# Layer 0 attention: query-side score units issued together with key-side score matmuls from opposite row halves, in pairs

A Trainium2 kernel in raw Bass, reviewed for correctness before it was run.

## The reference

~~~python
import numpy as np
import jax
import jax.numpy as jnp
def _softmax(x, axis=-1):
    return jax.nn.softmax(x, axis=axis)
def _gelu(x):
    return jax.nn.gelu(x, approximate=True)
def _silu(x):
    return jax.nn.silu(x)
def _sigmoid(x):
    return jax.nn.sigmoid(x)
def _layernorm(x, axis=-1, eps=1e-05):
    m = jnp.mean(x, axis=axis, keepdims=True)
    v = jnp.var(x, axis=axis, keepdims=True)
    return (x - m) / jnp.sqrt(v + eps)
def _scatter_add(tgt, idx, src, axis=0):
    return tgt.at[idx].add(src)
def _segment_sum(src, seg, n):
    return jax.ops.segment_sum(src, seg, n)
kernel_name = 'mk_recurrent_d2_jaxref_r8_2ba5a2'
def setup_inputs(seed: int=0):
    np.random.seed(seed)
    _w = jnp.asarray
    def _L0_attn_setup():
        import jax, jax.numpy as jnp
        import numpy as np
        EMB = 128
        HEADS = 16
        HEAD_DIM = EMB // HEADS
        MAX_LEN = 125
        key = jax.random.key(seed)
        ks = jax.random.split(key, 11)
        s = 0.02
        x = jax.random.normal(ks[0], (4, 128, EMB), dtype=jnp.float32)
        Wq = jax.random.normal(ks[1], (EMB, EMB), dtype=jnp.float32) * s
        bq = jnp.zeros((EMB,), dtype=jnp.float32)
        Wk = jax.random.normal(ks[2], (EMB, EMB), dtype=jnp.float32) * s
        bk = jnp.zeros((EMB,), dtype=jnp.float32)
        Wv = jax.random.normal(ks[3], (EMB, EMB), dtype=jnp.float32) * s
        bv = jnp.zeros((EMB,), dtype=jnp.float32)
        Wp = jax.random.normal(ks[4], (EMB, EMB), dtype=jnp.float32) * s
        bp = jnp.zeros((EMB,), dtype=jnp.float32)
        bias_table = jax.random.normal(ks[5], (2 * MAX_LEN - 1, HEADS), dtype=jnp.float32) * 0.02
        temperature = jnp.ones((1,), dtype=jnp.float32)
        return {'x': x, 'Wq': Wq, 'bq': bq, 'Wk': Wk, 'bk': bk, 'Wv': Wv, 'bv': bv, 'Wp': Wp, 'bp': bp, 'bias_table': bias_table, 'temperature': temperature}
    _L0_attn_in = _L0_attn_setup()
    def _L0_ffn_setup():
        import jax, jax.numpy as jnp
        import numpy as np
        B, S, DIM = (2, 256, 128)
        HID = 256
        E, NSH, TOPK = (8, 2, 2)
        def _ffn(x, w1, w2, w3):
            return jax.nn.silu(x @ w1.T) * (x @ w3.T) @ w2.T
        key = jax.random.key(seed)
        ks = jax.random.split(key, 8)
        sc = 0.02
        return {'x': jax.random.normal(ks[0], (B, S, DIM), jnp.float32), 'router_w': jax.random.normal(ks[1], (E, DIM), jnp.float32) * sc, 'expert_bias': jnp.zeros((E,), jnp.float32), 'w1': jax.random.normal(ks[2], (E, HID, DIM), jnp.float32) * sc, 'w3': jax.random.normal(ks[3], (E, HID, DIM), jnp.float32) * sc, 'w2': jax.random.normal(ks[4], (E, DIM, HID), jnp.float32) * sc, 'sw1': jax.random.normal(ks[5], (NSH, HID, DIM), jnp.float32) * sc, 'sw3': jax.random.normal(ks[6], (NSH, HID, DIM), jnp.float32) * sc, 'sw2': jax.random.normal(ks[7], (NSH, DIM, HID), jnp.float32) * sc}
    _L0_ffn_in = _L0_ffn_setup()
    def _L1_attn_setup():
        import jax, jax.numpy as jnp
        import numpy as np
        D_MODEL = 128
        NUM_HEADS = 16
        B, S = (1, 512)
        key = jax.random.key(seed)
        kx, kq, kk, kv, ko = jax.random.split(key, 5)
        std = (1.0 / D_MODEL) ** 0.5
        def trunc(k):
            return std * jax.random.truncated_normal(k, -3.0, 3.0, (D_MODEL, D_MODEL), dtype=jnp.float32)
        return {'x': jax.random.normal(kx, (B, S, D_MODEL), dtype=jnp.float32), 'W_Q': trunc(kq), 'W_K': trunc(kk), 'W_V': trunc(kv), 'W_O': trunc(ko)}
    _L1_attn_in = _L1_attn_setup()
    def _L1_ffn_setup():
        import jax, jax.numpy as jnp
        import numpy as np
        B, T, C = (4, 256, 128)
        H = 128
        E_ATT = 8
        E_MOE = 8
        I = 128
        MIN_ATT = 2
        MIN_MOE = 2
        EPS_LN = 1e-05
        def _normalize(x, axis):
            n = jnp.linalg.norm(x, axis=axis, keepdims=True)
            return x / jnp.maximum(n, 1e-12)
        def _layernorm(x, w, b):
            m = jnp.mean(x, axis=-1, keepdims=True)
            v = jnp.mean(jnp.square(x - m), axis=-1, keepdims=True)
            return (x - m) / jnp.sqrt(v + EPS_LN) * w + b
        def _gating(flat_hs, sim, gates, min_experts):
            logits = _normalize(flat_hs, -1) @ _normalize(sim, 0) - jax.nn.sigmoid(gates)
            gated = jax.nn.relu(logits)
            mask = (gated > 0).astype(gated.dtype)
            inactive = jnp.sum(mask, axis=1) == 0
            _, idx = jax.lax.top_k(logits, min_experts)
            onehot = jnp.sum(jax.nn.one_hot(idx, logits.shape[-1], dtype=gated.dtype), axis=1)
            put = inactive[:, None] & (onehot > 0)
            mask = jnp.where(put, 1.0, mask)
            masked = jnp.where(mask > 0, gated, -jnp.inf)
            return jax.nn.softmax(masked, axis=-1)
        key = jax.random.key(seed)
        ks = jax.random.split(key, 12)
        d = {}
        d['x'] = jax.random.normal(ks[0], (B, T, C), dtype=jnp.float32)
        d['ln1_w'] = jnp.ones((C,), jnp.float32)
        d['ln1_b'] = jnp.zeros((C,), jnp.float32)
        d['ln2_w'] = jnp.ones((C,), jnp.float32)
        d['ln2_b'] = jnp.zeros((C,), jnp.float32)
        d['smha_sim'] = jax.random.normal(ks[1], (C, E_ATT), dtype=jnp.float32)
        d['smha_gates'] = jnp.zeros((E_ATT,), jnp.float32)
        sq = 1.0 / np.sqrt(C + H)
        d['q_proj'] = jax.random.normal(ks[2], (E_ATT, C, H), dtype=jnp.float32) * sq
        d['k_proj'] = jax.random.normal(ks[3], (E_ATT, C, H), dtype=jnp.float32) * sq
        d['v_proj'] = jax.random.normal(ks[4], (E_ATT, C, H), dtype=jnp.float32) * sq
        d['o_proj'] = jax.random.normal(ks[5], (E_ATT, H, C), dtype=jnp.float32) * sq
        d['moe_sim'] = jax.random.normal(ks[6], (C, E_MOE), dtype=jnp.float32)
        d['moe_gates'] = jnp.zeros((E_MOE,), jnp.float32)
        d['w1'] = jax.random.normal(ks[7], (E_MOE, C, I), dtype=jnp.float32) * (1.0 / np.sqrt(C))
        d['w2'] = jax.random.normal(ks[8], (E_MOE, I, C), dtype=jnp.float32) * (1.0 / np.sqrt(I))
        return d
    _L1_ffn_in = _L1_ffn_setup()
    _d = {'L0_attn_x': _L0_attn_in['x'], 'L0_attn_Wq': _L0_attn_in['Wq'], 'L0_attn_bq': _L0_attn_in['bq'], 'L0_attn_Wk': _L0_attn_in['Wk'], 'L0_attn_bk': _L0_attn_in['bk'], 'L0_attn_Wv': _L0_attn_in['Wv'], 'L0_attn_bv': _L0_attn_in['bv'], 'L0_attn_Wp': _L0_attn_in['Wp'], 'L0_attn_bp': _L0_attn_in['bp'], 'L0_attn_bias_table': _L0_attn_in['bias_table'], 'L0_attn_temperature': _L0_attn_in['temperature'], 'L0_ffn_router_w': _L0_ffn_in['router_w'], 'L0_ffn_expert_bias': _L0_ffn_in['expert_bias'], 'L0_ffn_w1': _L0_ffn_in['w1'], 'L0_ffn_w3': _L0_ffn_in['w3'], 'L0_ffn_w2': _L0_ffn_in['w2'], 'L0_ffn_sw1': _L0_ffn_in['sw1'], 'L0_ffn_sw3': _L0_ffn_in['sw3'], 'L0_ffn_sw2': _L0_ffn_in['sw2'], 'L1_attn_W_Q': _L1_attn_in['W_Q'], 'L1_attn_W_K': _L1_attn_in['W_K'], 'L1_attn_W_V': _L1_attn_in['W_V'], 'L1_attn_W_O': _L1_attn_in['W_O'], 'L1_ffn_ln1_w': _L1_ffn_in['ln1_w'], 'L1_ffn_ln1_b': _L1_ffn_in['ln1_b'], 'L1_ffn_ln2_w': _L1_ffn_in['ln2_w'], 'L1_ffn_ln2_b': _L1_ffn_in['ln2_b'], 'L1_ffn_smha_sim': _L1_ffn_in['smha_sim'], 'L1_ffn_smha_gates': _L1_ffn_in['smha_gates'], 'L1_ffn_q_proj': _L1_ffn_in['q_proj'], 'L1_ffn_k_proj': _L1_ffn_in['k_proj'], 'L1_ffn_v_proj': _L1_ffn_in['v_proj'], 'L1_ffn_o_proj': _L1_ffn_in['o_proj'], 'L1_ffn_moe_sim': _L1_ffn_in['moe_sim'], 'L1_ffn_moe_gates': _L1_ffn_in['moe_gates'], 'L1_ffn_w1': _L1_ffn_in['w1'], 'L1_ffn_w2': _L1_ffn_in['w2']}
    _x0 = _d['L0_attn_x']
    _d['L0_attn_x'] = jax.random.normal(jax.random.fold_in(jax.random.key(seed), 1), (2, 1024, 128), dtype=_x0.dtype)
    del _x0
    return _d
def reference(L0_attn_x, L0_attn_Wq, L0_attn_bq, L0_attn_Wk, L0_attn_bk, L0_attn_Wv, L0_attn_bv, L0_attn_Wp, L0_attn_bp, L0_attn_bias_table, L0_attn_temperature, L0_ffn_router_w, L0_ffn_expert_bias, L0_ffn_w1, L0_ffn_w3, L0_ffn_w2, L0_ffn_sw1, L0_ffn_sw3, L0_ffn_sw2, L1_attn_W_Q, L1_attn_W_K, L1_attn_W_V, L1_attn_W_O, L1_ffn_ln1_w, L1_ffn_ln1_b, L1_ffn_ln2_w, L1_ffn_ln2_b, L1_ffn_smha_sim, L1_ffn_smha_gates, L1_ffn_q_proj, L1_ffn_k_proj, L1_ffn_v_proj, L1_ffn_o_proj, L1_ffn_moe_sim, L1_ffn_moe_gates, L1_ffn_w1, L1_ffn_w2):
    def _L0_attn_ref(x, Wq, bq, Wk, bk, Wv, bv, Wp, bp, bias_table, temperature):
        import jax, jax.numpy as jnp
        import numpy as np
        EMB = 128
        HEADS = 16
        HEAD_DIM = EMB // HEADS
        MAX_LEN = 125
        B, N, C = x.shape
        H, D = (HEADS, C // HEADS)
        def split_heads(t):
            return t.reshape(B, N, H, D).transpose(0, 2, 1, 3)
        q = split_heads(x @ Wq + bq)
        k = split_heads(x @ Wk + bk)
        v = split_heads(x @ Wv + bv)
        energy = jnp.einsum('bhqd,bhkd->bhqk', q, k)
        pos = jnp.arange(N)
        rel = pos[:, None] - pos[None, :] + (N - 1)
        rel = jnp.clip(rel, 0, bias_table.shape[0] - 1)
        bias = bias_table[rel].transpose(2, 0, 1)
        energy = energy + bias[None]
        scaling = jnp.sqrt(jnp.float32(C))
        temp = jnp.clip(temperature[0], 0.1, 10.0)
        att = jax.nn.softmax(energy / (scaling * temp), axis=-1)
        out = jnp.einsum('bhqk,bhkd->bhqd', att, v)
        out = out.transpose(0, 2, 1, 3).reshape(B, N, C)
        return out @ Wp + bp
    def _L0_ffn_ref(x, router_w, expert_bias, w1, w3, w2, sw1, sw3, sw2):
        import jax, jax.numpy as jnp
        import numpy as np
        B, S, DIM = (2, 256, 128)
        HID = 256
        E, NSH, TOPK = (8, 2, 2)
        def _ffn(x, w1, w2, w3):
            return jax.nn.silu(x @ w1.T) * (x @ w3.T) @ w2.T
        bs, sl, d = x.shape
        xf = x.reshape(-1, d)
        shared = jnp.zeros_like(xf)
        for i in range(sw1.shape[0]):
            shared = shared + _ffn(xf, sw1[i], sw2[i], sw3[i])
        logits = xf @ router_w.T + expert_bias
        rw, sel = jax.lax.top_k(logits, TOPK)
        rw = jax.nn.softmax(rw.astype(jnp.float32), axis=-1).astype(x.dtype)
        onehot = jax.nn.one_hot(sel, E, dtype=x.dtype)
        combine = jnp.einsum('tk,tke->te', rw, onehot)
        def body(acc, ew):
            e1, e3, e2, cw = ew
            acc = acc + cw[:, None] * _ffn(xf, e1, e2, e3)
            return (acc, None)
        out, _ = jax.lax.scan(body, jnp.zeros_like(xf), (w1, w3, w2, combine.T))
        out = out + shared
        return out.reshape(bs, sl, -1)
    def _L1_attn_ref(x, W_Q, W_K, W_V, W_O):
        import jax, jax.numpy as jnp
        import numpy as np
        D_MODEL = 128
        NUM_HEADS = 16
        B, S = (1, 512)
        Bx, Sx, Dm = x.shape
        H = NUM_HEADS
        d_attn = Dm // H
        Q = x @ W_Q.T
        K = x @ W_K.T
        V = x @ W_V.T
        Q = Q.reshape(Bx, Sx, H, d_attn).transpose(0, 2, 1, 3)
        K = K.reshape(Bx, Sx, H, d_attn).transpose(0, 2, 1, 3)
        V = V.reshape(Bx, Sx, H, d_attn).transpose(0, 2, 1, 3)
        scale = 1.0 / jnp.sqrt(jnp.asarray(d_attn, dtype=x.dtype))
        attn = jnp.einsum('bhqd,bhkd->bhqk', Q, K) * scale
        causal = jnp.tril(jnp.ones((Sx, Sx), dtype=bool))
        attn = jnp.where(causal, attn, jnp.asarray(-jnp.inf, dtype=attn.dtype))
        probs = jax.nn.softmax(attn, axis=-1)
        y = jnp.einsum('bhqk,bhkd->bhqd', probs, V)
        y = y.transpose(0, 2, 1, 3).reshape(Bx, Sx, Dm)
        return y @ W_O.T
    def _L1_ffn_ref(x, ln1_w, ln1_b, ln2_w, ln2_b, smha_sim, smha_gates, q_proj, k_proj, v_proj, o_proj, moe_sim, moe_gates, w1, w2):
        import jax, jax.numpy as jnp
        import numpy as np
        B, T, C = (4, 256, 128)
        H = 128
        E_ATT = 8
        E_MOE = 8
        I = 128
        MIN_ATT = 2
        MIN_MOE = 2
        EPS_LN = 1e-05
        def _normalize(x, axis):
            n = jnp.linalg.norm(x, axis=axis, keepdims=True)
            return x / jnp.maximum(n, 1e-12)
        def _layernorm(x, w, b):
            m = jnp.mean(x, axis=-1, keepdims=True)
            v = jnp.mean(jnp.square(x - m), axis=-1, keepdims=True)
            return (x - m) / jnp.sqrt(v + EPS_LN) * w + b
        def _gating(flat_hs, sim, gates, min_experts):
            logits = _normalize(flat_hs, -1) @ _normalize(sim, 0) - jax.nn.sigmoid(gates)
            gated = jax.nn.relu(logits)
            mask = (gated > 0).astype(gated.dtype)
            inactive = jnp.sum(mask, axis=1) == 0
            _, idx = jax.lax.top_k(logits, min_experts)
            onehot = jnp.sum(jax.nn.one_hot(idx, logits.shape[-1], dtype=gated.dtype), axis=1)
            put = inactive[:, None] & (onehot > 0)
            mask = jnp.where(put, 1.0, mask)
            masked = jnp.where(mask > 0, gated, -jnp.inf)
            return jax.nn.softmax(masked, axis=-1)
        b, t, c = x.shape
        n1 = _layernorm(x, ln1_w, ln1_b)
        rw = _gating(n1.reshape(b * t, c), smha_sim, smha_gates, MIN_ATT).reshape(b, t, -1)
        q = jnp.einsum('btc,ech,bte->bth', n1, q_proj, rw)
        k = jnp.einsum('btc,ech,bte->bth', n1, k_proj, rw)
        v = jnp.einsum('btc,ech,bte->bth', n1, v_proj, rw)
        scale = 1.0 / jnp.sqrt(jnp.asarray(q.shape[-1], q.dtype))
        scores = jnp.einsum('bth,bsh->bts', q, k) * scale
        causal = jnp.tril(jnp.ones((t, t), dtype=bool))
        scores = jnp.where(causal, scores, -jnp.inf)
        attn = jnp.einsum('bts,bsh->bth', jax.nn.softmax(scores, axis=-1), v)
        attn_out = jnp.einsum('bth,ehc,bte->btc', attn, o_proj, rw)
        hs = x + attn_out
        n2 = _layernorm(hs, ln2_w, ln2_b)
        rw2 = _gating(n2.reshape(b * t, c), moe_sim, moe_gates, MIN_MOE).reshape(b, t, -1)
        inter = jax.nn.gelu(jnp.einsum('btc,eci->btei', n2, w1), approximate=False)
        moe_out = jnp.einsum('btei,eic,bte->btc', inter, w2, rw2)
        return hs + moe_out
    x = L0_attn_x
    xn = _layernorm(x, axis=-1)
    s = _L0_attn_ref(xn, L0_attn_Wq, L0_attn_bq, L0_attn_Wk, L0_attn_bk, L0_attn_Wv, L0_attn_bv, L0_attn_Wp, L0_attn_bp, L0_attn_bias_table, L0_attn_temperature)
    g = _silu(_L0_ffn_ref(xn, L0_ffn_router_w, L0_ffn_expert_bias, L0_ffn_w1, L0_ffn_w3, L0_ffn_w2, L0_ffn_sw1, L0_ffn_sw3, L0_ffn_sw2))
    x = x + s * g
    xn = _layernorm(x, axis=-1)
    s = _L1_attn_ref(xn, L1_attn_W_Q, L1_attn_W_K, L1_attn_W_V, L1_attn_W_O)
    g = _silu(_L1_ffn_ref(xn, L1_ffn_ln1_w, L1_ffn_ln1_b, L1_ffn_ln2_w, L1_ffn_ln2_b, L1_ffn_smha_sim, L1_ffn_smha_gates, L1_ffn_q_proj, L1_ffn_k_proj, L1_ffn_v_proj, L1_ffn_o_proj, L1_ffn_moe_sim, L1_ffn_moe_gates, L1_ffn_w1, L1_ffn_w2))
    x = x + s * g
    return x
_drawn_inputs = setup_inputs
def setup_inputs(seed=0):
    import zlib
    import numpy as np
    out = dict(_drawn_inputs(seed))
    spreads = {'L0_attn_bq': (0.0, 0.8),
     'L0_attn_bk': (0.0, 2.0),
     'L0_attn_bv': (0.0, 0.8),
     'L0_attn_bp': (0.0, 0.8),
     'L0_ffn_expert_bias': (0.0, 0.8),
     'L1_ffn_ln1_w': (1.0, 0.6),
     'L1_ffn_ln1_b': (0.0, 0.632),
     'L1_ffn_ln2_w': (1.0, 0.6),
     'L1_ffn_ln2_b': (0.0, 2.0),
     'L1_ffn_smha_gates': (0.0, 0.8),
     'L1_ffn_moe_gates': (0.0, 1.008)}
    factors = {'L0_attn_Wq': 8.0,
     'L0_attn_Wk': 8.0,
     'L0_attn_Wv': 8.0,
     'L0_attn_Wp': 8.0,
     'L0_attn_bias_table': 200.0,
     'L0_ffn_router_w': 8.0,
     'L0_ffn_w1': 8.0,
     'L0_ffn_w3': 8.0,
     'L0_ffn_w2': 8.0,
     'L0_ffn_sw1': 8.0,
     'L0_ffn_sw3': 8.0,
     'L0_ffn_sw2': 8.0,
     'L1_ffn_smha_sim': 3.901,
     'L1_ffn_q_proj': 8.0,
     'L1_ffn_k_proj': 8.0,
     'L1_ffn_v_proj': 3.978,
     'L1_ffn_o_proj': 4.038}
    for name, (base, spread) in spreads.items():
        noise = np.random.default_rng([zlib.crc32(name.encode()), seed]).standard_normal(out[name].shape)
        drawn = base * np.exp(spread * noise) if base else spread * noise
        out[name] = jnp.asarray(drawn.astype(out[name].dtype))
    for name, factor in factors.items():
        out[name] = (out[name] * factor).astype(out[name].dtype)
    return out
~~~

## The kernel before

This version passed the check below.

Parts that the change does not touch are left out, as marked.

~~~python
import math
from contextlib import ExitStack
import concourse.bass as bass
from concourse import mybir
F32 = mybir.dt.float32
BF16 = mybir.dt.bfloat16
F32R = mybir.dt.float32r
ALU = mybir.AluOpType
ACT = mybir.ActivationFunctionType
AX = mybir.AxisListType
P = 128
C = 128
BATCH, SEQ = 2, 1024
TOK = BATCH * SEQ
NT = TOK // P
NC = TOK // 512
HEADS, HD = 16, 8
HG = 4
NG = HEADS // HG
GROUPS = BATCH * NG
KT = SEQ // P
PARTS = 3
PAIRS = HG // 2
HALVES = 2 * GROUPS
ROWS = 6 * HD
TROWS = ROWS + PARTS
Q_ROWS = ((0, 0, 3), (1, 3, 2), (2, 5, 1))
K_ROWS = ((0, 3), (3, 2), (5, 1))
RINGS, LEAD_RING = (3, 4), 2
ST_BANKS = (4, 3)
EXP = 8
FFN_SEQ = EXP + 2
UNITS = 2 * FFN_SEQ * NC
FFN_LAG = 3
LEAD_FROM, LEAD_REST = 10, 8
LEAD_SCORES = 2 * (UNITS - LEAD_FROM) + LEAD_REST
SCORES_A_HALF = 26
REL = 249
DREV = 384
NEG = -1.0e30
LN_EPS = 1e-5
class Chain:
    def __init__(self, eng, sem):
        self.eng, self.sem, self.n, self.term = eng, sem, 0, 0
    def link(self, ins):
        self.n += 1
        ins.then_inc(self.sem, 1)
        self.eng.wait_ge(self.sem, self.term + self.n)
    def enter(self, it, per):
        self.start, self.per, self.term = self.n, per, it * per
    def leave(self, iters):
        assert self.n - self.start == self.per, (self.n - self.start, self.per)
        self.n, self.term = self.start + self.per * iters, 0
def t_steps(layer, H):
    h = H % 2
    if layer == 0:
        return [(kt, 0) for kt in range(KT)]
    return [(kt, max(0, kt - 4 * h) * P) for kt in range(4 * h + 4)]
def s_units(layer, H):
    h = H % 2
    out = []
    for q in ((2, 3, 0, 1) if h == 0 else (4, 5, 6, 7)):
        width = SEQ if layer == 0 else (q + 1) * P
        for kh in range(2):
            w = min(512, width - 512 * kh)
            if w > 0:
                out += [("S", H, 2 * pr + hh, q, kh, w) for pr in range(PAIRS) for hh in ((0, 1), (1, 0))[layer]]
    return out
def lead_parts(first):
    parts, n = [[] for _ in range(LEAD_FROM)] + [[]], 0
    for what in first:
        if what[0] in ("S", "M") and n == 2:
            parts.append([])
            n = 0
        n += what[0] == "S"
        parts[-1].append(what)
    return parts
LAG = (1, 2)
COMBINE_AFTER, MAX_AFTER = 1, (8, 5)
GATE_HALF, COMB_HALF = 4, 7
TAIL = [(HALVES - 2, i) for i in range(4)] + [(HALVES - 1, i) for i in range(8)]
AHEAD = 16
def stands_before(layer, H, stream, ends):
    if layer == 0:
        upto = min(LEAD_SCORES + SCORES_A_HALF * H, KT * HG * 2 * HALVES // 2)
        return [n for n, what in enumerate(stream) if what[0] == "S"][upto - 1] + 1
    return [n for n, what in enumerate(stream) if what[0] == "S"][ends[0] + 14 - 1] + 1
def s_stream(layer):
    stream, late, ends = [], [], []
    for H in range(HALVES):
        for n, what in enumerate(s_units(layer, H)):
            stream.append(what)
            late = [(name, K, k - 1) for name, K, k in late]
            stream += [(name, K) for name, K, k in late if k == 0]
            late = [x for x in late if x[2] > 0]
        ends.append(len(stream))
        late += [("K", H, COMBINE_AFTER), ("M", H, MAX_AFTER[layer])]
    return stream + [(name, K) for name, K, k in late], ends
def first_of_pair(what):
    return what[0] == "S" and what[2] % 2 == 0
def second_of_pair(what):
    return what[0] == "S" and what[2] % 2 == 1
def two_halves(layer, H):
    return layer == 0 or H % 2 == 1
def cost(what):
    return what[5] + 60 if what[0] == "S" else 200
def even_steps(stream, first):
    at, plan = first, []
    for H in range(HALVES):
        here = []
        for i in range(len(t_steps(1, H))):
            count = HG if H else (10, 10, 10, 12)[i]
            n, step = 0, []
            while at < len(stream) and (n < count or stream[at][0] != "S"):
                step.append(stream[at])
                n += stream[at][0] == "S"
                at += 1
            assert n in (0, count)
            here.append(step)
        if H == COMB_HALF:
            here[2].append(("C",))
        plan.append(here)
    assert at == len(stream)
    return plan
def partners(step):
    count = sum(what[0] == "S" for what in step)
    wider = (count - HG) // 2
    slots, n = [[] for _ in range(HG)], 0
    room = [1 + 2 * (wider // HG + (j < wider % HG)) if count else 0 for j in range(HG)]
    j = 0
    for what in step:
        if what[0] == "S" and sum(w[0] == "S" for w in slots[j]) == room[j]:
            j += 1
        slots[j].append(what)
    return slots
def s_plan(layer):
    stream, ends = s_stream(layer)
    if layer == 1:
        first = stands_before(1, 0, stream, ends)
        return stream[:first], even_steps(stream, first)
    marks = [min(stands_before(layer, H, stream, ends), len(stream)) if H + 1 < HALVES else len(stream) for H in range(HALVES)]
    plan = []
    for H in range(HALVES):
        part = stream[marks[H]:marks[H + 1] if H + 1 < HALVES else len(stream)]
        steps = t_steps(layer, H)
        t_total, total = sum(512 - off for _, off in steps), sum(cost(x) for x in part)
        here, done, i, t_done = [[] for _ in steps], 0, 0, 512 - steps[0][1]
        for what in part:
            while i < len(steps) - 1 and done * t_total >= total * t_done and not (layer == 0 and second_of_pair(what)):
                i += 1
                t_done += 512 - steps[i][1]
            here[i].append(what)
            done += cost(what)
        plan.append(here)
    return stream[:marks[0]], plan
def ring_of(layer):
    first, plan = s_plan(layer)
    place, n = {}, 0
    for what in first + [w for H in plan for step in H for w in step]:
        if what[0] != "K":
            place[what] = n
            n += 1
    return place, n
def ring_banks(layer, first, count):
    lead = sum(what[0] != "K" for what in first) if layer == 0 else 0
    banks = [U % (LEAD_RING if U < lead else RINGS[layer]) for U in range(count)]
    before = [max((V for V in range(U) if banks[V] == banks[U]), default=None) for U in range(count)]
    return banks, before
TILES = BATCH * KT
VALUES_AT = 6
MULTIPLY = {}
for _n, (_first, _per) in enumerate(((7, 2), (11, 4), (15, 2), (19, 4))):
    for _e in range(EXP):
        MULTIPLY.setdefault(_first + _e // _per, []).append((_n, _e))
SUMS_AT = {12: 0, 14: 1, 20: 2, 22: 3}
STEPS = 23
CHAIN_0 = {"hs": 14, "stats": 15, "sqrt": 15, "norm": 16, "z": 17, "split": 19, "rows": 18, "logits": 19, "gate": 20, "comb": 21}
CHAIN_1 = {"hs": 22, "stats": 23, "sqrt": 23, "norm": 23, "z": 26, "split": 29, "rows": 28, "logits": 30, "gate": 31, "comb": 33}
def turn_places():
    order = []
    def chain(b, plan, n):
# ... lines 182 to 185 left out
        for name in ("rows", "logits", "comb"):
            if n == plan[name]:
                order.append((name, b))
    for i in range(STEPS + 2 * EXP):
        if 2 <= i < TILES + 2:
            order.extend([("P", i - 2, part) for part in range(1 + ((i - 2) % KT >= 4))])
        chain(0, CHAIN_0, i)
        chain(1, CHAIN_1, i)
    return {what: n for n, what in enumerate(order)}
TURN = turn_places()
def block_net(nc, a, out):
    ctx = ExitStack()
    with ctx:
        def sb(name, shape, dt=F32):
            return ctx.enter_context(nc.sbuf_tensor(name, shape, dt))
        def sem(name):
            return ctx.enter_context(nc.semaphore(name))
        def dram(name, shape, dt):
            return nc.dram_tensor(name, shape, dt).ap()
# ... lines 205 to 209 left out
        PS = ctx.enter_context(nc.psum_tensor("PS", [P, 8 * 512], F32))
# ... lines 211 to 245 left out
        with ExitStack() as over:
            def part(name, kib, dt=F32R):
                return over.enter_context(nc.sbuf_tensor(name, [P, kib * 256], dt))
# ... lines 249 to 268 left out
        k_at = [[48 + 4 * (G % 4) for G in range(GROUPS)], [48, 52, 56, 60, 32, 36, 40, 44]]
        Qs = [[bf(k, 4).rearrange("p (r t) -> p r t", r=PAIRS) for k in q_at[l]] for l in range(2)]
        Ks = [[bf(k, 4).rearrange("p (r t) -> p r t", r=PAIRS) for k in k_at[l]] for l in range(2)]
        ones_rows = bf(62, 2)[0:32 * PARTS, :]
        V = at(64, 8).rearrange("p (g k c) -> p g k c", g=GROUPS, k=KT)
# ... lines 274 to 277 left out
        OT = at(100, 32).rearrange("p (g q) -> p g q", g=GROUPS)
        Hst = [bf(k, 6).rearrange("p (r x c) -> p r x c", r=PAIRS, x=2 * PARTS) for k in (132, 138, 40, 16)]
        xtok = at(32, 8).rearrange("p (t c) -> p t c", t=NT)
        ztok = at(40, 8).rearrange("p (t c) -> p t c", t=NT)
# ... lines 282 to 295 left out
        RB = [fw[:, n * 1024:(n + 1) * 1024].rearrange("p (s q) -> p s q", s=2) for n in (0, 4)]
# ... lines 297 to 329 left out
        PT = [at(132, 8).rearrange("p (k q) -> p k q", k=KT // 2), at(80, 16).rearrange("p (k q) -> p k q", k=KT)]
# ... lines 331 to 385 left out
        FIRST_LOADS, LATE_LOADS = 8, 20
        first_units, unit_plan, place, n_units, ring_bank, ring_before = [], [], [], [], [], []
        for l in range(2):
            first_part, planned = s_plan(l)
            first_units.append(first_part)
            unit_plan.append(planned)
            where, count = ring_of(l)
            place.append(where)
            n_units.append(count)
            banks, before = ring_banks(l, first_part, count)
            ring_bank.append(banks)
            ring_before.append(before)
        lead = lead_parts(first_units[0])
        assert len(lead) == UNITS + LEAD_REST // 2 and all(len(part) > 0 for part in lead[LEAD_FROM:])
        def row_bank(c):
            return (2, 1, 2, 3)[c]
        def st_bank(l, m, lo=0, hi=512):
            return bank(7 - ST_BANKS[l] + m % ST_BANKS[l], lo, hi)
        def expert_of(k):
# ... lines 405 to 411 left out
        def steps_before(l, H):
            return sum(len(t_steps(l, K)) for K in range(H))
        def last_s(l, H):
            return max(place[l][w] for w in s_units(l, H)) + 1
        def two_before(l, H):
            return sum(1 for K in range(H + 1) if two_halves(l, K))
        def sum_step(l, H):
            return 3 if H % 2 == 0 or l == 0 else 4
        def turn_bank(what, lo=0, hi=512):
            return bank(4 + TURN[what] % 2, lo, hi)
# ... lines 422 to 440 left out
        def load_group(eng, l, G, pieces=range(4)):
            for piece in pieces:
                hh = piece // 2
                dr, rows, at_ = ((q_dram[l], ROWS, q_at[l]), (k_dram[l], TROWS, k_at[l]))[piece % 2]
                src = bass.AP(tensor=dr.tensor, offset=(G * HG + hh) * rows * SEQ,
                              ap=[[SEQ, rows], [2 * rows * SEQ, PAIRS], [1, SEQ]])
                dst = bf(at_[G], 4)[64 * hh:64 * hh + rows, :].rearrange("p (r t) -> p r t", r=PAIRS)
                eng.dma_start(dst, src).then_inc(att[l][f"ld{G // 2}"], 16)
        def proj_weights(eng, n, name):
# ... lines 450 to 468 left out
        def _(sp):
# ... lines 470 to 472 left out
            first = [(dst[:, 0, :], a[name]) for dst, name in ((wq, "L0_attn_Wq"), (wk, "L0_attn_Wk"), (wv, "L0_attn_Wv"))]
            first += [(cols[:, k:k + 1], a[name].rearrange("(p a) -> p a", a=1)) for k, name in enumerate(("L0_attn_bq", "L0_attn_bk"))]
            first += [(temp, a["L0_attn_temperature"].partition_broadcast(P)), (bvb[:, :], a["L0_attn_bv"].partition_broadcast(P)),
                      (erow[:, 0, :], a["L0_ffn_expert_bias"].partition_broadcast(P))]
            assert len(first) == FIRST_LOADS
            for dst, src in first:
                sp.dma_start(dst, src).then_inc(w_in, 16)
# ... lines 480 to 491 left out
            late += [(erow[:, k, :], a[name].partition_broadcast(P)) for k, name in ((1, "L1_ffn_smha_gates"), (2, "L1_ffn_moe_gates"))]
            late += [(cols[:, k:k + 1], a[name].rearrange("(p a) -> p a", a=1)) for k, name in enumerate((
                "L0_attn_bp", "L1_ffn_ln1_w", "L1_ffn_ln1_b", "L1_ffn_ln2_w", "L1_ffn_ln2_b"), 2)]
            late += [(dst[:, 1, :], a[name]) for dst, name in ((wq, "L1_WQT"), (wk, "L1_WKT"), (wv, "L1_WVT"))]
            for l, name in enumerate(("L0_attn_Wp", "L1_WOT")):
                w_v = a[name].rearrange("(g j d) c -> j d g c", g=NG, j=HG)
                late += [(wo[32 * j:32 * j + HD, l, :, :], w_v[j]) for j in range(HG)]
            assert len(late) == LATE_LOADS
            for dst, src in late:
                sp.dma_start(dst, src).then_inc(late_in, 16)
# ... lines 502 to 507 left out
            def max_rows(l, H):
# ... lines 509 to 512 left out
                for j in range(HG):
                    row, first = 64 * (j % 2) + ROWS, 12 * (PAIRS * (j % 2) + j // 2)
                    dst = Qs[l][G][row:row + PARTS, j // 2, 512 * h:512 * (h + 1)].rearrange("p (q t) -> p q t", t=P)
                    sp.dma_start(dst, mrow[first:first + 12, H % 2, :]).then_inc(A["m_ld"], 16)
# ... lines 517 to 520 left out
            def sums_back(l, H):
                A = att[l]
# ... lines 523 to 529 left out
            def attention_feed(l, then):
                A = att[l]
# ... lines 532 to 563 left out
            def first_feed():
                A = att[0]
                for n, part in enumerate(lead):
                    if n < UNITS:
                        expert_loads(n)
# ... lines 569 to 660 left out
        def _(pool):
# ... lines 662 to 691 left out
            def attention(l):
                A = att[l]
# ... lines 694 to 797 left out
        def _(act):
# ... lines 799 to 820 left out
            def attention(l, loads):
                A = att[l]
# ... lines 823 to 836 left out
                for H in range(HALVES):
                    if H in loads:
                        loads[H]()
                    for i, (kt, off) in enumerate(t_steps(l, H)):
# ... lines 841 to 845 left out
                        for j in range(HG):
                            act.wait_ge(A["st_ps"], m + 1)
                            w = 512 - off
                            s.activation(Pr[:, m % 8, 0:w], st_bank(l, m, 0, w), ACT.Exp).then_inc(A["e_done"], 1)
                            m += 1
                        if H >= 1 and i == 0:
# ... lines 852 to 1037 left out
            for b in range(BATCH):
                for u in range(2 * EXP):
                    U = 16 * b + u
# ... lines 1041 to 1055 left out
        def _(dve):
# ... lines 1057 to 1174 left out
            def gate_logits(n):
                lg = gate_bufs(n)[0]
                dve.wait_ge(norm_ready, n)
                own.link(v.tensor_scalar(gl[:, n, 128:152], gl[:, n, 128:152], 1e-12, None, ALU.max))
                own.link(v.reciprocal(gl[:, n, 128:152], gl[:, n, 128:152]))
                raw = gl[:, n, 0:128].rearrange("p (t e) -> p t e", e=EXP)
# ... lines 1181 to 1191 left out
            def second_logits(b):
                part, n = gl[:, 2 - 2 * b, :], 2 + b
                lg = gate_bufs(n)[0]
                dve.wait_ge(norm_ready, n)
                own.link(v.tensor_scalar(part[:, 64:80], part[:, 64:80], 1e-12, None, ALU.max))
                own.link(v.reciprocal(part[:, 64:80], part[:, 64:80]))
                raw = part[:, 0:64].rearrange("p (t e) -> p t e", e=EXP)
# ... lines 1199 to 1245 left out
            def unit(x, end):
                if x < end:
# ... lines 1248 to 1253 left out
                    v.tensor_tensor(Xe[x % 2], n1T[:, tok], rwb[x % EXP][:, tok], ALU.mult).then_inc(x_made, 1)
                if x >= 1 and x != EXP or x == end:
                    hi, lo = unit_x(x - 1)
                    dve.wait_ge(ehi_made, x)
                    v.tensor_tensor(lo, Xe[(x - 1) % 2], hi, ALU.subtract).then_inc(elo_made, 1)
            def attention(l):
                A = att[l]
                def sequence(units):
                    for what in units:
                        if what[0] == "K":
                            H = what[1]
# ... lines 1265 to 1269 left out
                        U = place[l][what]
                        dve.wait_ge(A["ring_full"], U + 1)
                        if what[0] == "S":
                            _, H, j, q, kh, w = what
                            n = 8 * (j % 2) + 4 * (j // 2) + q % 4
                            v.reduce_max(mx[:, H % 2, kh, n:n + 1], bank(ring_bank[l][U], 0, w), axis=AX.X, negate=True).then_inc(A["ring_free"], 1)
                        elif what[0] == "M":
                            H = what[1]
# ... lines 1278 to 1288 left out
                if l == 0:
                    for n, part in enumerate(lead):
                        if 4 <= n < UNITS:
                            ffn_unit(n)
# ... lines 1293 to 1297 left out
                for H in range(HALVES):
                    for i in range(len(t_steps(l, H))):
                        if l == 1 and H == GATE_HALF and i == 0:
                            gate_logits(1)
# ... lines 1302 to 1318 left out
            dve.wait_ge(w_in, 16 * FIRST_LOADS)
            own.link(v.tensor_scalar(qscale, temp, 0.1, 10.0, ALU.max, ALU.min))
            own.link(v.tensor_scalar(qscale, qscale, math.sqrt(C), None, ALU.mult))
            own.link(v.reciprocal(qscale, qscale))
# ... lines 1323 to 1476 left out
        def _(pe):
# ... lines 1478 to 1489 left out
            def project_qk(l, q_first, k_first, ready):
                for b in range(BATCH):
                    for w, first, done in ((wq, q_first, q_ps), (wk, k_first, k_ps)):
                        for c in (2 * b, 2 * b + 1):
                            ready(c)
                            mm(bank(first + c), w[:, l, :], xnT[:, 512 * c:512 * (c + 1)]).then_inc(done, 1)
            def project_v(l, first, ready):
                for c in range(NC):
# ... lines 1498 to 1505 left out
            def gate_rows(n, srcT, b_rows, b_out):
# ... lines 1507 to 1509 left out
                for c in range(NC):
                    part = slice(512 * c, 512 * (c + 1))
                    dst = PS[32 * c:32 * (c + 1), 512 * b_rows:512 * (b_rows + 1)]
                    ins = mm(dst, router[:, n, :], srcT[:, part], stop=not n)
                    if n:
                        ins = mm(dst, sum_col[:, :], sq[:, part], start=False)
# ... lines 1516 to 1523 left out
            def attention(l):
                A = att[l]
                def flip_of(row, half):
                    return (flip, flip_sw)[(half + row // 64) % 2][row:row + 64, :]
                def s_adds(what, dst):
                    _, H, j, q, kh, w = what
                    G, pr, row = H // 2, j // 2, 64 * (j % 2)
                    if l == 0 and q < 2 and kh == 1:
                        h0 = 256 if q == 0 else 384
                        pieces = []
                        for part in range(PARTS):
                            for half in range(2):
                                rows = slice(64 - 64 * half, P - 64 * half) if (part, half) != (PARTS - 1, 1) else slice(0, P)
                                pieces.append((dst[rows, h0:512], flip_of(row, half)[:, rows], Hst[G % NG][row:row + 64, pr, PARTS * half + part, 0:512 - h0]))
                        return pieces
                    if l == 1 and q // 4 == kh:
                        return [(dst[:, w - P:w], m_[row:row + 64, :], o_[row:row + 64, :])
                                for m_, o_ in zip(*((mask_kq, mask_kq_sw), (identb, identb_sw)) if row == 0 else
                                                  ((mask_kq_sw, mask_kq), (identb_sw, identb)))]
                    return []
                def s_main(what, dst, alone):
                    _, H, j, q, kh, w = what
                    G, pr, row = H // 2, j // 2, 64 * (j % 2)
                    return mm(dst, Qs[l][G][row:row + ROWS, pr, q * P:(q + 1) * P], Ks[l][G][row:row + ROWS, pr, 512 * kh:512 * kh + w], stop=alone)
                def add_in_turn(adds, done):
                    for n in range(len(adds[0])):
                        for dst, weights, moving in (adds[0][n], adds[1][n]):
                            ins = mm(dst, weights, moving, start=False, stop=n == len(adds[0]) - 1)
                            if n == len(adds[0]) - 1:
                                ins.then_inc(done, 1)
                def wait_ring(U):
                    if ring_before[l][U] is not None:
                        pe.wait_ge(A["ring_free"], ring_before[l][U] + 1)
                def ring_unit(what):
                    if what[0] == "K":
                        return
                    U = place[l][what]
                    if what[0] == "S":
                        _, H, j, q, kh, w = what
                        if what == s_units(l, H)[0] and H % 4 == 0:
                            pe.wait_ge(A[f"ld{H // 4}"], 64)
                        if what == s_units(l, H)[0] and H % 4 == 2:
                            pe.wait_ge(A[f"ld{H // 4}"], 128)
                        if l == 0 and H % 2 == 0 and q < 2:
                            pe.wait_ge(h_ld[H // 2 % NG], 64)
                    elif what[0] == "M":
                        pe.wait_ge(A["mp_ready"], what[1] + 1)
                    else:
                        pe.wait_ge(comb_ready, 2)
                    if what[0] == "S":
                        dst = bank(ring_bank[l][U], 0, what[5])
                        adds = s_adds(what, dst)
                        if l == 1 or not adds:
                            wait_ring(U)
                            ins = s_main(what, dst, not adds)
                            for n, (dst, weights, moving) in enumerate(adds):
                                ins = mm(dst, weights, moving, start=False, stop=n == len(adds) - 1)
                            ins.then_inc(A["ring_full"], 1)
                        elif first_of_pair(what):
                            other = what[:2] + (what[2] + 1,) + what[3:]
                            assert place[l][other] == U + 1
                            dst2 = bank(ring_bank[l][U + 1], 0, what[5])
                            wait_ring(U)
                            s_main(what, dst, False)
                            wait_ring(U + 1)
                            s_main(other, dst2, False)
                            add_in_turn((adds, s_adds(other, dst2)), A["ring_full"])
                        return
                    wait_ring(U)
                    if what[0] == "M":
                        mm(bank(ring_bank[l][U], 0, P)[0:48, :], mparts[:, what[1] % 2, :], identb[:, :]).then_inc(A["ring_full"], 1)
                    else:
                        nc.tensor.transpose(bank(ring_bank[l][U], 0, P), gate_bufs(1)[4][:, :, :].rearrange("p e t -> p (e t)"),
                                            ident[:, :]).then_inc(A["ring_full"], 1)
                def st_adds(H, i, j, dst):
                    kt, off = t_steps(l, H)[i]
                    G, h, pr, row = H // 2, H % 2, j // 2, 64 * (j % 2)
                    wide = range(1 if kt == KT - 2 else 2) if l == 0 and h == 0 and kt >= KT - 2 else ()
                    if wide:
                        pieces = []
                        for q in wide:
                            x0 = P * (len(wide) - 1 - q)
                            for part in range(PARTS):
                                for half in range(2):
                                    cols = slice(64 - 64 * half, P - 64 * half)
                                    pieces.append((dst[:, q * P + cols.start:q * P + cols.stop],
                                                   Hst[G % NG][row:row + 64, pr, PARTS * half + part, x0:x0 + P], flip_of(row, half)[:, cols]))
                        return pieces
                    if l == 1 and kt * P == 512 * h + off:
                        return [(dst[:, 0:P], o_[row:row + 64, :], m_[row:row + 64, :])
# ... lines 1614 to 1616 left out
                def st_main(H, i, j, alone):
                    kt, off = t_steps(l, H)[i]
                    G, pr, row = H // 2, j // 2, 64 * (j % 2)
                    m = HG * (steps_before(l, H) + i) + j
                    if m >= ST_BANKS[l]:
# ... lines 1622 to 1624 left out
                    q0 = 512 * (H % 2) + off
                    return mm(st_bank(l, m, 0, 512 - off), Ks[l][G][row:row + TROWS, pr, kt * P:(kt + 1) * P],
                              Qs[l][G][row:row + TROWS, pr, q0:q0 + 512 - off], stop=alone)
                def st_step(H, i, j):
                    m = HG * (steps_before(l, H) + i) + j
                    adds = st_adds(H, i, j, st_bank(l, m))
                    if l == 1 or not adds:
                        ins = st_main(H, i, j, not adds)
                        for n, (dst, weights, moving) in enumerate(adds):
                            ins = mm(dst, weights, moving, start=False, stop=n == len(adds) - 1)
                        ins.then_inc(A["st_ps"], 1)
                    elif j % 2 == 0:
                        st_main(H, i, j, False)
                        st_main(H, i, j + 1, False)
                        add_in_turn((adds, st_adds(H, i, j + 1, st_bank(l, m + 1))), A["st_ps"])
                def both(H, i, j, what):
                    m, U = HG * (steps_before(l, H) + i) + j, place[l][what]
                    _, HS, js, q, kh, w = what
                    assert j % 2 != js % 2
                    if what == s_units(l, HS)[0] and HS % 4 == 0:
# ... lines 1645 to 1647 left out
                    dst = bank(ring_bank[l][U], 0, w)
                    keys, queries = st_adds(H, i, j, st_bank(l, m)), s_adds(what, dst)
                    ins = st_main(H, i, j, not keys)
                    if not keys:
                        ins.then_inc(A["st_ps"], 1)
                    wait_ring(U)
                    ins = s_main(what, dst, not queries)
                    if not queries:
                        ins.then_inc(A["ring_full"], 1)
                    for n in range(2):
                        for adds, done in ((keys, A["st_ps"]), (queries, A["ring_full"])):
                            if adds:
                                dst, weights, moving = adds[n]
                                ins = mm(dst, weights, moving, start=False, stop=n == 1)
                                if n == 1:
                                    ins.then_inc(done, 1)
                def av_step(H, i):
                    steps = t_steps(l, H)
                    kt, off = steps[i]
                    G = H // 2
                    n = steps_before(l, H) + i
# ... lines 1669 to 1675 left out
                    for j in range(HG):
                        ins = mm(PS[32 * j:32 * (j + 1), 7 * 512 + off:8 * 512], Vst[:, G % 2, kt, j, :],
                                 Pr[:, (HG * n + j) % 8, 0:512 - off], start=i == 0, stop=i == len(steps) - 1)
                    ins.then_inc(A["av_done"], 1)
                if l == 0:
                    for n, part in enumerate(lead):
                        if n == 4:
                            comb_T(0, 1)
                        if n == LEAD_FROM:
                            pe.wait_ge(cb_ev, 1)
                        if n < UNITS:
                            gate_product(n)
                        if n < UNITS:
                            linear_product(n)
                        for what in part:
                            ring_unit(what)
                        if FFN_LAG <= n < UNITS + FFN_LAG:
                            down_product(n - FFN_LAG)
                else:
                    for what in first_units[l][:AHEAD]:
                        ring_unit(what)
                    transposes(lambda t: zz[:, t, :], 4, lambda c: pe.wait_ge(z_ready, 8 + c + 1))
                    pe.wait_ge(tr_ev, 20)
                    gate_rows(1, n1T, 4, 6)
                    pe.wait_ge(ss_ready, 1)
                    for what in first_units[l][AHEAD:]:
                        ring_unit(what)
                before = None
                for H in range(HALVES):
                    pe.wait_ge(A["m_ld"], 64 * (H + 1))
                    for i in range(len(t_steps(l, H))):
                        todo = unit_plan[l][H][i]
                        n = len(todo)
                        slots = partners(todo) if l else [todo[n * j // HG:n * (j + 1) // HG] for j in range(HG)]
                        for j in range(HG):
                            behind = slots[j]
                            if l and behind and behind[0][0] == "S":
                                both(H, i, j, behind[0])
                                behind = behind[1:]
                            else:
                                st_step(H, i, j)
                            if j == 2 and before:
                                av_step(*before)
                            for what in behind:
                                ring_unit(what)
                            if l == 1 and (H, i) in TAIL[2:EXP + 2] and j != 2:
                                expert_unit(TAIL.index((H, i)) - 2, {0: (0,), 1: (1,), 3: (2,)}[j])
                        before = (H, i)
                        if l == 0 and H == HALVES - 1:
                            first_projection(i)
                av_step(*before)
                pe.wait_ge(A["ring_free"], n_units[l])
            def first_projection(i):
                if i == 0:
                    pe.wait_ge(att[0]["ring_free"], n_units[0])
                    pe.wait_ge(att[0]["r_done"], HALVES // 2)
                if i < 4:
                    c = i // 2
                    for g in (2 * (i % 2), 2 * (i % 2) + 1):
                        ins = mm(bank(c), wo[:, 0, g, :], OT[:, g, 512 * c:512 * (c + 1)], start=g == 0, stop=g == NG - 1)
                    if i % 2:
                        ins.then_inc(att[0]["pj_ps"], 1)
                if i in (3, 4):
                    token_rows(i - 3)
            def token_rows(c):
                pe.wait_ge(att[0]["pj_ev"], c + 1)
                transposes(lambda t: xT[:, t * P:(t + 1) * P], row_bank(c) - c, nothing, (c,))
            def nothing(c):
                pass
            def queries_keys(b):
                for w, first, done in ((wq, (4, 0)[b], q_ps), (wk, (6, 2)[b], k_ps)):
                    for c in range(2):
                        mm(bank(first + c), w[:, 1, :], xnT[:, 1024 * b + 512 * c:1024 * b + 512 * (c + 1)]).then_inc(done, 1)
            def token_values(b):
                for c in range(2):
                    for k in range(4):
                        t = KT * b + 4 * c + k
                        ins = mm(bank((0, 6)[b] + c, P * k, P * (k + 1)), xnT[:, t * P:(t + 1) * P], wv[:, 1, :])
                    ins.then_inc(v_ps, 1)
            def expert_unit(x, projections=range(3)):
# ... lines 1756 to 1860 left out
            def take_turn(what):
                n = TURN[what]
                if n >= 2:
                    pe.wait_ge(turn_free[n % 2], n // 2)
            def scores(i):
                b, qt = i // KT, i % KT
                w = (qt + 1) * P
# ... lines 1868 to 1885 left out
            def attended(n):
# ... lines 1887 to 1895 left out
                for kt in range(4 * half + 4):
                    off = max(0, kt - 4 * half) * P
                    ins = mm(bank(6, off, 512), vtok[b][:, kt, :], PT[half][:, kt, off:512], start=kt == 0, stop=kt == 4 * half + 3)
                ins.then_inc(o1_ps, 1)
# ... lines 1900 to 1940 left out
            for i in range(STEPS):
                if i < TILES:
                    scores(i)
                if i == 1:
                    pe.wait_ge(x_ev, 8)
# ... lines 1946 to 1961 left out
            MOE_LAG = 3
# ... lines 1963 to 1986 left out
_NAMES = ["L0_attn_x", "L0_attn_Wq", "L0_attn_bq", "L0_attn_Wk", "L0_attn_bk", "L0_attn_Wv", "L0_attn_bv", "L0_attn_Wp",
# ... lines 1988 to 1990 left out
def kernel(**inputs):
# ... lines 1992 to 2008 left out
    for name, value in laid.items():
        value = np.ascontiguousarray(value)
        arrays["in_" + name] = value
        args[name] = nc.dram_tensor("in_" + name, value.shape, mybir.dt.from_np(value.dtype), kind="ExternalInput").ap()
    out = nc.dram_tensor("out_x", (BATCH, SEQ, C), F32, kind="ExternalOutput").ap()
# ... lines 2014 to 2017 left out
~~~

## The change

Layer 1 already issues key-side score matmuls next to query-side ones whose operands sit in the other 64 rows, so that the two can overlap in the array. This change brings layer 0 to the same scheme. Query-side units now come in odd-even order, steps are cut only where a pair begins, and `by_pairs` gives each step at most two pairs. A pair without bias additions is issued through `both`; the others keep the `st_step` and `ring_unit` path.

~~~diff
--- before.py
+++ after.py
@@ -63,9 +63,9 @@
         width = SEQ if layer == 0 else (q + 1) * P
         for kh in range(2):
             w = min(512, width - 512 * kh)
             if w > 0:
-                out += [("S", H, 2 * pr + hh, q, kh, w) for pr in range(PAIRS) for hh in ((0, 1), (1, 0))[layer]]
+                out += [("S", H, 2 * pr + hh, q, kh, w) for pr in range(PAIRS) for hh in (1, 0)]
     return out
 def lead_parts(first):
     parts, n = [[] for _ in range(LEAD_FROM)] + [[]], 0
     for what in first:
@@ -96,11 +96,17 @@
         ends.append(len(stream))
         late += [("K", H, COMBINE_AFTER), ("M", H, MAX_AFTER[layer])]
     return stream + [(name, K) for name, K, k in late], ends
 def first_of_pair(what):
+    return what[0] == "S" and what[2] % 2 == 1
+def second_of_pair(what):
     return what[0] == "S" and what[2] % 2 == 0
-def second_of_pair(what):
-    return what[0] == "S" and what[2] % 2 == 1
+def by_pairs(step):
+    pairs, n = [[], []], -1
+    for what in step:
+        n += first_of_pair(what)
+        pairs[max(n, 0)].append(what)
+    return pairs
 def two_halves(layer, H):
     return layer == 0 or H % 2 == 1
 def cost(what):
     return what[5] + 60 if what[0] == "S" else 200
@@ -145,9 +151,9 @@
         steps = t_steps(layer, H)
         t_total, total = sum(512 - off for _, off in steps), sum(cost(x) for x in part)
         here, done, i, t_done = [[] for _ in steps], 0, 0, 512 - steps[0][1]
         for what in part:
-            while i < len(steps) - 1 and done * t_total >= total * t_done and not (layer == 0 and second_of_pair(what)):
+            while i < len(steps) - 1 and done * t_total >= total * t_done and (layer == 1 or first_of_pair(what)):
                 i += 1
                 t_done += 512 - steps[i][1]
             here[i].append(what)
             done += cost(what)
@@ -1579,9 +1585,9 @@
                             for n, (dst, weights, moving) in enumerate(adds):
                                 ins = mm(dst, weights, moving, start=False, stop=n == len(adds) - 1)
                             ins.then_inc(A["ring_full"], 1)
                         elif first_of_pair(what):
-                            other = what[:2] + (what[2] + 1,) + what[3:]
+                            other = what[:2] + (what[2] - 1,) + what[3:]
                             assert place[l][other] == U + 1
                             dst2 = bank(ring_bank[l][U + 1], 0, what[5])
                             wait_ring(U)
                             s_main(what, dst, False)
@@ -1705,8 +1711,26 @@
                     pe.wait_ge(A["m_ld"], 64 * (H + 1))
                     for i in range(len(t_steps(l, H))):
                         todo = unit_plan[l][H][i]
                         n = len(todo)
+                        if l == 0:
+                            for p, units in enumerate(by_pairs(todo)):
+                                scores = [what for what in units if what[0] == "S"]
+                                together = scores and not st_adds(H, i, 0, st_bank(0, 0)) and not s_adds(scores[0], bank(0))
+                                for j in (2 * p, 2 * p + 1):
+                                    if together:
+                                        both(H, i, j, scores[j % 2])
+                                    else:
+                                        st_step(H, i, j)
+                                    if j == 2 and before:
+                                        av_step(*before)
+                                for what in units:
+                                    if not (together and what[0] == "S"):
+                                        ring_unit(what)
+                            before = (H, i)
+                            if H == HALVES - 1:
+                                first_projection(i)
+                            continue
                         slots = partners(todo) if l else [todo[n * j // HG:n * (j + 1) // HG] for j in range(HG)]
                         for j in range(HG):
                             behind = slots[j]
                             if l and behind and behind[0][0] == "S":
@@ -1720,10 +1744,8 @@
                                 ring_unit(what)
                             if l == 1 and (H, i) in TAIL[2:EXP + 2] and j != 2:
                                 expert_unit(TAIL.index((H, i)) - 2, {0: (0,), 1: (1,), 3: (2,)}[j])
                         before = (H, i)
-                        if l == 0 and H == HALVES - 1:
-                            first_projection(i)
                 av_step(*before)
                 pe.wait_ge(A["ring_free"], n_units[l])
             def first_projection(i):
                 if i == 0:
~~~

## The check

The check is the build for the chip, then a run in the instruction-level simulator with its race detector on. The run must end, and the outputs must be finite and agree with the reference within bounds. The ways it can end:

A. it passes
B. a data race: two accesses to the same memory (SBUF, PSUM or DRAM) that nothing orders, a PSUM bank conflict among them
C. a semaphore race: a wait that different increments can meet, or an increment or clear that is not ordered with a wait and can change what the wait sees
D. deadlock or hang: instructions wait on each other for ever, whether the build finds the cycle, the simulator stops, or the run times out
E. NaN or inf turns up in an output or on the way
F. wrong values: finite, but they differ from the reference by more than the check allows
G. a read of memory that was never written or still holds another tile's data, or an access out of bounds
H. the build refuses the kernel: no space, an operand or instruction that the hardware rules do not allow, or a check of the builder such as low-precision accumulation
I. the chip stops the program with an error

## The review, before the run

**Ring protocol (highest risk).** PE writes ring banks and raises `ring_full`. DVE consumes in plan order with `dve.wait_ge(A["ring_full"], U + 1)`. This is a bare count, so PE must issue units exactly in `place` order. The old layer 0 slots were contiguous slices of `todo` and kept that order. The new loop issues a pair's two S units through `both`, then everything else in `units`. That keeps the order only if every M follows its pair's scores.

- Inside a half this holds. M is inserted after 8 S units, which is a pair end. `s_plan` advances a step only at `first_of_pair`, so M stays behind its pair.
- K falls between two scores, but it has no ring number and PE ignores it.

**First step of a half.** Its start comes from `stands_before`, not from the pair rule.

- `UNITS` = 2·10·4 = 80, so `LEAD_SCORES` = 2·70+8 = 148, and marks stand after 148+26H scores.
- There are 32 scores per half, so the M units stand after 40, 72, …, 168, 200, 232, …
- For H=2 the mark is 148+52 = 200, and M of half 5 also stands right after score 200. `stands_before` returns the index just past that S, so the part for H=2 begins with `("M", 5)`. No other half collides.

Step (2, 0) is therefore [M5, S, S, S, S]. `by_pairs` starts with n = -1, and `max(n, 0)` puts M5 at the head of pair 0.

`together` is true there. `st_adds` is empty at kt=0, since it needs kt ≥ 6. Score 200 counted from 0 is H=6, index 8, that is q=3, kh=0, so `s_adds` is empty too.

**Numbers.** M5 has U = 200+5 = 205 (bank 1). The two scores have U = 206 (bank 2) and 207 (bank 0). PE now issues 206, 207, then 205.

- The first score raises `ring_full` to 206, which is exactly what DVE awaits for M5. DVE then reads bank 1, which still holds the scores of U=202.
- PE's M5 matmul into bank 1 waits only for `mp_ready` and `ring_free` ≥ 203. Neither follows DVE's read, which is consumer event 206. Nothing orders that read against that write.
- U=207 waits for `ring_free` ≥ 205, meaning DVE has finished U=204. DVE's next ring item is M5, so it can read early in fact.

This is a PSUM read/write race between PE and DVE on one bank. The Trainium skill's PSUM page says such same-bank overlap must be guarded by semaphore. The maxima rows of half 5 would also be stale scores. The values are finite, because bank 1 has been written.

**Checked and found safe.**
- `by_pairs` overflow: a pair costs at least 1144 and a step spans about 1860–1910, so at most two pairs start in a step and there is no IndexError.
- Pair splitting: 148 and 26 are even, so no mark cuts a pair.
- `both` assertion: `scores[j % 2]` gives odd js for even j and even js for odd j.
- `other` with `what[2] - 1`: it is the next ring number; K is not counted.
- DVE's `mx` column depends on j and q, not on issue order.
- Layer 0 bias pairs: the first unit does both and the second returns; `st_step` likewise acts only on even j.
- Bias loads: on the query side `h_ld` is needed only for q<2, kh=1, which still goes through `ring_unit`.
- Tail: H=14 gets [K15, M15] with no scores, so `together` is falsy and M is issued normally.
- Banks: key-side banks 3–6, ring 0–2 and AV bank 7 stay disjoint.
- Layer 1 unit order is unchanged.

**Deadlock.** A third score can now precede `av_step` at j=2, and with an M in pair 0 it needs a free from the same step. The DVE waits are partly not shown, so a small doubt remains.

**Least trust.** `if not (together and what[0] == "S"): ring_unit(what)` placed after the `both` calls, at H=2, i=0.

Chances: A 5%, B 81%, C 2%, D 4%, E 1%, F 5%, G 1%, H 1%, I 0%.

Forecast: B.

## The result

The version failed with a data race.

~~~text
PsumBankConflict: PSUM bank conflict (core 0): DVE READ(PS) and the earlier PE WRITE(PS) both use PSUM bank 1, partitions 0-31, and nothing orders them: the earlier instruction is PE instruction #1175 and engine DVE is only synchronized with PE instructions through #1172. Two engines may not access one 2048-byte PSUM bank within the same 32-partition quadrant at the same time, reads included and whether or not their bytes overlap (here partitions 0-47 on PE and 0-47 on DVE): the bank is one single-ported RAM per partition and the hardware does not arbitrate. On trn2 the NEFF runs to completion and NRT reports TRAINIUM_NC_ERROR_TYPE_PSUM_COLLISION (NRT_EXEC_COMPLETED_WITH_ERR, code 1004), a colliding read can return corrupted data and a colliding Activation or DVE write is mostly dropped; measured for every pairing of a PE write, an Activation read or write and a DVE read or write in one block, clean across quadrants and across banks. Order the two with a semaphore wait, or put them on different banks. (neuron-cc's scheduler fences such pairs, in a pass concourse does not run; Tile serializes the accesses to each PSUM bank.)
Prior Instruction I-9547 :  PE Matmult wait:S[ring_free0]>=203 out=[dt.float32@PS_set+512:[[4096, 48], [1, 128]]] in=[dt.bfloat16@identb_set:[[128, 128], [1, 128]], dt.bfloat16@mparts_set+48:[[96, 128], [1, 48]]] start_tensor_calc=True stop_tensor_calc=True tile_size=(128, 64) tile_position=(0, 0)  update:S[ring_full0]++1
Current Instruction I-5162 : DVE TensorCopy wait:S[m_ld0]>=256 out=[dt.bfloat16@mrow_set+128:[[256, 48], [1, 128]]] in=[dt.float32@PS_set+512:[[4096, 48], [1, 128]]]  update:S[ring_free0]++1
  Fi
~~~

## The repair

A later version passed the same check. Against the failing version:

~~~diff
--- before.py
+++ after.py
@@ -1710,18 +1710,20 @@
                 for H in range(HALVES):
                     pe.wait_ge(A["m_ld"], 64 * (H + 1))
                     for i in range(len(t_steps(l, H))):
                         todo = unit_plan[l][H][i]
                         n = len(todo)
                         if l == 0:
                             for p, units in enumerate(by_pairs(todo)):
                                 scores = [what for what in units if what[0] == "S"]
                                 together = scores and not st_adds(H, i, 0, st_bank(0, 0)) and not s_adds(scores[0], bank(0))
+                                while units and units[0][0] != "S":
+                                    ring_unit(units.pop(0))
                                 for j in (2 * p, 2 * p + 1):
                                     if together:
                                         both(H, i, j, scores[j % 2])
                                     else:
                                         st_step(H, i, j)
                                     if j == 2 and before:
                                         av_step(*before)
                                 for what in units:
                                     if not (together and what[0] == "S"):
~~~

## Why

The fault is the issue order in the new layer 0 loop. For a pair that is issued `together`, it first sends the pair's two scores through `both(H, i, j, scores[j % 2])`. Everything else in the list follows in `for what in units: if not (together and what[0] == "S"): ring_unit(what)`. A unit that stands in front of its scores is therefore issued behind them. `by_pairs` puts such a unit there: `n` starts at -1 and `pairs[max(n, 0)]` appends it to the head of pair 0.

**Where it happens.**
- M of half K stands after 40 + 32K scores for K up to 14; M15 closes the stream. The plan for half H begins after 148 + 26H scores for H up to 14; that of half 15 is empty.
- These two counts meet only at H = 2 and K = 5: 148 + 52 = 200 = 40 + 160. The plan of half 14 is [K15, M15] and holds no score.
- Step cuts happen only at `first_of_pair`, so no other step of layer 0 that holds scores begins with an M.
- Step (2, 0) is [M5, S, S, S, S].
- M5 is ring unit 200 + 5 = 205, in bank 205 % 3 = 1. The next scores are 206 and 207. They have no bias pieces, and neither has the key side at kt = 0, so `together` holds.

**The order of events.**
- PE issues the j=0 key-side matmul and score 206, the j=1 key-side matmul and score 207, and then M5.
- `ring_full` is only a count. DVE takes M5 next, after `dve.wait_ge(A["ring_full"], U + 1)` with U + 1 = 206. Score 206 supplies that increment.
- M5 itself waits for `mp_ready` ≥ 6 and for `ring_free` ≥ 203, because unit 202 was the last user of bank 1. Nothing places M5's write before DVE's read.

**The message.**
- It shows the PE matmul with `wait:S[ring_free0]>=203`, stationary operand `mparts_set+48` (slot 1, an odd half), output `PS_set+512` (bank 1).
- The DVE copy goes to `mrow_set+128` (slot 1) and waits for `m_ld0` ≥ 256 = 4·64, which fits half 5 reusing the slot of half 3. The code of that wait is left out.
- PE is at #1175 and DVE is synchronised through #1172. The three matmuls after score 206 are the j=1 key-side one, score 207 and M5 itself. This fits if each matmul takes one number.
- PE's write is the earlier access there, so the run shows a missing order, not a stale read.

**The repair.** `while units and units[0][0] != "S": ring_unit(units.pop(0))` issues leading units before the `both` calls. PE then follows ring order 205, 206, 207 again. M5's own completion raises the count to 206, so DVE's wait covers the right write. This cures the cause and does not merely silence the check. `units` is a fresh list from `by_pairs`, so `unit_plan` is not altered. Units behind the scores keep their old path, which was already in order.

The odd-even order, `what[2] - 1` and the cut condition are kept unchanged in the later version that passed, so they are not the cause.

**Not settled.** No run shows whether the copied values were right, or whether the outputs would have gone wrong.

## On a chip

Yes, depending on timing: DVE may start the copy while PE writes bank 1, or before M5 has written it, since no semaphore orders them. The Trainium skill's PSUM page says such a collision raises an error with status 1004 and can return wrong data; by the code, an early read would take old scores as the maxima of half 5. No chip run is shown.

## The review in hindsight

The review named the cause and chose the right letter. The deciding step was to treat the first step of a half apart: "Its start comes from `stands_before`, not from the pair rule." It then solved 148 + 26H against the positions of M, found H = 2 and M5, and carried this to unit 205, bank 1 and `ring_free` ≥ 203. The tool message prints that same bank and that same wait.

One point goes further than the run. The review says DVE "then reads bank 1, which still holds the scores of U=202". In the reported interleaving PE's write came first, and DVE's copy also waited for `m_ld0`. The stale read is allowed by the code but was not observed. This does not affect the forecast.

## What to carry to other kernels

When a ring's consumer waits on a bare count, the producer must issue units in exactly the numbered order, because the wait counts increments and cannot tell which unit raised them. In a change that regroups or pairs issued work, check what becomes of items that stand in front of the first group, and work out with numbers where each list begins if its boundaries come from a different rule than the grouping. One coincidence of boundaries among all the trips is enough to break the order.
